# A change to a kernel

A Trainium2 kernel in raw Bass. Each change is traced through the code before it is run; then its result is given, and at the end why.

## The inputs

The reference program's inputs, by name, type and shape:

~~~text
L0_attn_x: float32 [16, 1024, 512]
L0_attn_Wq: float32 [512, 512]
L0_attn_bq: float32 [512]
L0_attn_Wk: float32 [512, 512]
L0_attn_bk: float32 [512]
L0_attn_Wv: float32 [512, 512]
L0_attn_bv: float32 [512]
L0_attn_Wo: float32 [512, 512]
L0_attn_bo: float32 [512]
L0_ffn_gate_w: float32 [8, 512]
L0_ffn_w1: float32 [8, 512, 512]
L0_ffn_b1: float32 [8, 512]
L0_ffn_w2: float32 [8, 512, 512]
L0_ffn_b2: float32 [8, 512]
~~~

## The kernel

This version passes the check below. Parts that the changes do not touch are left out, as marked.

~~~python
from contextlib import ExitStack
import numpy as np
import concourse.bass as bass
import concourse.mybir as mybir
F32 = mybir.dt.float32
F32R = mybir.dt.float32r
I32 = mybir.dt.int32
ALU = mybir.AluOpType
ACT = mybir.ActivationFunctionType
AXX = mybir.AxisListType.X
P = 128
HEADS, HD = 16, 32
D = HEADS * HD
KD = D // P
HPG = P // HD
TPB = 4
BT = TPB * P
E = 8
EH = E // 2
DH = D // 2
HW = DH + EH
LN_EPS = 1e-5
DEN_EPS = 1e-6
CAPACITY_FACTOR = 1.25
CREDIT = 2
NBANK = 6
CHUNKS = {(0, 0): [("Q", 0)], (0, 1): [("K", 0)], (0, 2): [("Q", 1)],
          (1, 0): [("K", 1)], (1, 1): [("Q", 2)], (1, 2): [("K", 2)],
          (2, 0): [("K", 3)], (2, 1): [("Q", 3)], (2, 2): [("V", 0)],
# ... lines 30 to 35 stand in the diff
    uses = []
    for kind, j in CHUNKS[c, n]:
        uses += [(kind, j)] if kind != "V" else [("V", (j, 0)), ("V", (j, 1))]
    return uses
def ring_uses():
    uses = []
    for c in range(TPB):
        last = c == TPB - 1
        uses += [("T", c)] + chunk_of(c, 0)
        uses += [("R", g) for g in range(KD)] * last
        uses += chunk_of(c, 1) + scores_of((c + 1) % TPB) + chunk_of(c, 2) + [("DEN", 0)] * (c == TPB - 2)
        uses += [("O", (c, 0)), ("O", (c, 1)), ("SKIP", c)] + [("SKIP", TPB)] * last
    return uses
def ring_uses_alone():
    uses = [("T", 0)]
    for c in range(TPB):
        if c < TPB - 1:
            uses += scores_of(c + 1) + [("T", c + 1)]
# ... lines 54 to 56 left out
BANK = {u: n % NBANK for n, u in enumerate(USES)}
assert len(USES) % NBANK == 0
def part_of(kind, place):
    if kind == "S":
        return "proj" if place[0] == 0 else "attn"
    return "attn" if kind in ("T", "O") else "proj"
def uses_of(parts):
    if parts == ("attn",):
# ... lines 65 to 68 left out
ALL = ("attn", "proj", "turn")
class Step:
    def __init__(self, i, off, parts, base):
        self.i, self.off, self.parts, self.base = i, off, parts, base
    def has(self, part):
        return part in self.parts
    def lin(self, k, off, c=0):
# ... lines 76 to 92 left out
    def __init__(self, handle, credit=0):
        self.handle, self.credit = handle, credit
    def at(self, n):
        n = n + self.credit
        assert not isinstance(n, int) or n > 0, "a wait that holds from the start"
        return n
CHOOSE_STEPS, SHIFTED = 20, 2
def attention(nc, ctx, io, n_blocks, keepers, capacity):
    z_all, ident, ones, keep, any_kept = (keepers[n] for n in ("z_all", "ident", "ones", "keep", "any_kept"))
    x_t = io["x"].rearrange("(n p) d -> n p d", p=P)
    x_feat = io["x_t"].rearrange("(k p) t -> p k t", p=P)
    moments_dram = nc.dram_tensor("moments_rows", (2, P, TPB, 2), F32, kind="Internal").ap()
    out_t = io["out"].rearrange("(n p) d -> n p d", p=P)
    def sb(name, shape, dt=F32):
        return ctx.enter_context(nc.sbuf_tensor(name, shape, dt))[:]
    def ps(name, shape):
        return ctx.enter_context(nc.psum_tensor(name, shape, F32))[:]
    def sem(name, credit=0):
        return Sem(ctx.enter_context(nc.semaphore(name)), credit)
# ... lines 112 to 116 left out
    x_in = sb("x_in", [P, KD, BT])
    x_rows = sb("x_rows", [P, P, TPB, 2])
    xt = [sb(f"xt_{h}", [P, KD, BT], F32R) for h in ("hi", "lo")]
    q_raw = sb("q_raw", [P, KD, BT])
    q_div = sb("q_div", [P, 2, KD, BT])
    k_t = sb("k_t", [P, 2, KD, BT])
    k_sum = sb("k_sum", [P, KD, BT])
    k_carry = sb("k_carry", [P, KD])
    e_tmp = sb("e_tmp", [P, 2, BT])
    v_tok = sb("v_tok", [P, TPB, D])
# ... lines 127 to 132 stand in the diff
    rden_high = sb("rden_high", [P, BT // 2], F32R)
    rden = sb("rden", [P, BT // 2], F32R)
    lo_rows = sb("lo_rows", [P, 1])
    causal = sb("causal", [P, P])
    diag_blocks = sb("diag_blocks", [P, P])
    head_cols = sb("head_cols", [P, 2, HD])
    spread = sb("spread", [P, 2, KD, P], F32R)
    bias = sb("bias", [P, 2, KD])
    bias_n = sb("bias_n", [P, 2, KD])
    bv_row = sb("bv_row", [P, D])
    bo_row = sb("bo_row", [P, D])
    bo_col = sb("bo_col", [P, KD])
    gw = sb("gw", [P, KD, E])
    gw_bo = sb("gw_bo", [P, KD, E])
    g_sum = sb("g_sum", [P, E])
    g_bo = sb("g_bo", [P, E])
# ... lines 149 to 151 left out
    std0 = sb("std0", [P, TPB])
    stats1 = sb("stats1", [P, TPB, 6])
    mv1 = sb("mv1", [P, TPB, 2])
    var1 = sb("var1", [P, TPB])
    rstd1 = sb("rstd1", [P, TPB])
    gate_x = sb("gate_x", [P, 2, TPB, E])
    gate_o = sb("gate_o", [P, TPB, E])
    order = sb("order", [P, E])
    count = sb("count", [P, 2, E])
    z_a = sb("z_a", [P, TPB, E])
# ... lines 162 to 169 stand in the diff
    def repeat(ap, n):
        return ap.unsqueeze(1).to_broadcast([ap.shape[0], n, ap.shape[1]])
    stages = {"wq_t": q_raw, "wk_t": k_t[:, 0], "wv_t": v_tok, "wo_t": k_t[:, 1], "wo": q_div[:, 0]}
    split_of = {"wq_t": w_q, "wk_t": w_k, "wv_t": w_v, "wo_t": w_o}
    SPLITS = list(split_of)
    spread_f = s_mask[:, 0:2]
    low = k_tok[:, 0:2 * KD * HPG].rearrange("p (s g j) -> p s g j", s=2, g=KD)
    w_load = {name: sem(f"load_{name}") for name in stages}
    ready = {name: sem(f"ready_{name}") for name in SPLITS}
    col_load, row_load, ident_set, const_set = (sem("col_load"), sem("row_load"), sem("ident_set"),
                                                sem("const_set"))
    bias_set, high_split, gate_sums, gate_split = (sem("bias_set"), sem("high_split"), sem("gate_sums"),
                                                   sem("gate_split"))
    COLS, ROWS, BIASES, CONSTS = 4 * 16, 2 * 16, 3, 22 + E
    READY = {"wq_t": 1, "wk_t": 1, "wv_t": 2, "wo_t": 4}
# ... lines 185 to 204 left out
    def split_high(act, name):
        act.wait_ge(w_load[name].handle, 16)
        stage, parts = weights(name)
        act.activation(parts[0], stage, ACT.Copy).then_inc(high_split.handle, 1)
    def split_low(dve, name):
        dve.wait_ge(high_split.handle, SPLITS.index(name) + 1)
        stage, parts = weights(name)
        dve.tensor_tensor(parts[1], stage, parts[0].bitcast(F32), ALU.subtract).then_inc(ready[name].handle, 1)
    def split_gates(dve, name, gates, n):
        w = split_of[name]
        dve.tensor_copy(gates_of(w[0]), gates).then_inc(gate_split.handle, 1)
        dve.wait_ge(gate_split.handle, n + 1)
        dve.tensor_tensor(gates_of(w[1]), gates, gates_of(w[0].bitcast(F32)), ALU.subtract
                          ).then_inc(ready[name].handle, 1)
    def set_biases(dve):
        dve.wait_ge(col_load.handle, COLS)
        dve.tensor_scalar(bias_n, bias, -1.0, None, ALU.mult).then_inc(bias_set.handle, 1)
        dve.wait_ge(bias_set.handle, 1)
        dve.tensor_scalar(bias, bias, 1.0, None, ALU.add).then_inc(bias_set.handle, 1)
        dve.tensor_tensor(gw_bo, gw, over(bo_col, E), ALU.mult).then_inc(bias_set.handle, 1)
    def set_from_constants(dve):
        dve.wait_ge(const_set.handle, CONSTS)
        dve.tensor_copy(spread, spread_f).then_inc(bias_set.handle, 1)
        dve.tensor_reduce(lo_rows, low.rearrange("p s g j -> p (s g j)"), AXX, ALU.add
                          ).then_inc(bias_set.handle, 1)
# ... lines 230 to 239 stand in the diff
        pe.wait_ge(w_load["wo"].handle, 16)
        pe.wait_ge(bias_set.handle, BIASES)
        pe.wait_ge(const_set.handle, CONSTS)
        for k in range(KD):
            for f in range(KD):
                pe.matmul(num_ps[:, 0, k * E:(k + 1) * E], stages["wo"][:, f, k * P:(k + 1) * P],
# ... lines 246 to 252 stand in the diff
        pool.memset(neg_half, -0.5).then_inc(const_set.handle, 1)
        pool.memset(ident, 0.0).then_inc(const_set.handle, 1)
        pool.wait_ge(const_set.handle, 2)
        pool.affine_select(out=ident, in_=ident, compare_op=ALU.not_equal, fill=1.0, base=0,
                           pattern=[[-1, P]], channel_multiplier=1).then_inc(ident_set.handle, 1)
    def set_constants(pool):
        n = [2]
        def link(ins):
            ins.then_inc(const_set.handle, 1)
            n[0] += 1
            pool.wait_ge(const_set.handle, n[0])
        link(pool.memset(ones, 1.0))
# ... lines 265 to 268 left out
        v = diag_blocks.rearrange("p (j e) -> p j e", j=HPG)
        link(pool.affine_select(out=v, in_=v, compare_op=ALU.is_ge, fill=0.0, base=0,
                                pattern=[[-HD, HPG], [0, HD]], channel_multiplier=1))
        link(pool.affine_select(out=v, in_=v, compare_op=ALU.is_ge, fill=0.0, base=HD - 1,
                                pattern=[[HD, HPG], [0, HD]], channel_multiplier=-1))
        link(pool.memset(head_cols, 0.0))
        for s in range(2):
            for h in range(2):
                row = 2 * HPG * s + HPG * h
                link(pool.tensor_copy(head_cols[:, s, row:row + HPG], v[:, :, 0]))
        link(pool.memset(kv_diag, 0.0))
        link(pool.memset(spread_f, 0.0))
        link(pool.memset(low, 0.0))
        for s in range(2):
            v = spread_f[:, s].rearrange("p g (j e) -> p g j e", j=HPG)
            for h in range(2):
                base = -(2 * HPG * s + HPG * h)
                link(pool.affine_select(out=v, in_=v, compare_op=ALU.not_equal, fill=1.0, base=base,
                                        pattern=[[-HD, KD], [-1, HPG], [0, HD]], channel_multiplier=1))
            link(pool.affine_select(out=low[:, s], in_=low[:, s], compare_op=ALU.not_equal, fill=-1.0,
                                    base=base, pattern=[[-HD, KD], [-1, HPG]], channel_multiplier=1))
        for e in range(E):
            link(pool.memset(order[:, e:e + 1], float(E - e)))
        assert n[0] == CONSTS
        pool.wait_ge(row_load.handle, ROWS)
    full = [sem(f"ring_full{k}") for k in range(NBANK)]
    free = [sem(f"ring_free{k}", CREDIT) for k in range(NBANK)]
    x_load = [sem(f"x_load{c}") for c in range(TPB)]
    xf_load, rows_out, rows_load = sem("xf_load"), sem("rows_out"), sem("rows_load")
    res_load = [sem(f"res_load{n}") for n in range(2)]
    stored = [sem(f"stored{n}", 16) for n in range(2)]
    x_stat, x_aggr, x_var, x_rstd, x_centred, x_normed = (sem("x_stat"), sem("x_aggr"), sem("x_var"),
                                                          sem("x_rstd"), sem("x_centred"), sem("x_normed"))
    xt_hi, xt_lo, phi_relu, phi_exp = sem("xt_hi"), sem("xt_lo"), sem("phi_relu"), sem("phi_exp")
# ... lines 303 to 309 stand in the diff
    waited = {e.engine: sem(f"waited_{n}") for n, e in enumerate((nc.sync, nc.vector, nc.gpsimd))}
    def give(eng, *sems):
        for s in sems:
            eng.sem_inc(s.handle, s.credit)
    base_m1 = [int(k < TPB) for k in range(NBANK)]
    base_0 = [a + b for a, b in zip(base_m1, per_bank(("proj", "turn")))]
    def base_at(t):
        return [a + b * t for a, b in zip(base_0, per_bank(ALL))]
    def run(eng, body, after_first=lambda: None):
        body(Step(0, -2, ("turn",), [0] * NBANK))
        after_first()
        body(Step(0, -1, ("proj", "turn"), base_m1))
        for t in range(n_blocks - 2):
            body(Step(0, t, ALL, base_at(t)))
        t = n_blocks - 2
        body(Step(0, t, ("attn", "proj"), base_at(t)))
        body(Step(0, t + 1, ("attn",), [a + b for a, b in zip(base_at(t), per_bank(("attn", "proj")))]))
    def kv_before(st, c, each=1):
        par = st.off % 2
        per = 2 * TPB - 1
        return st.i * (per * each) + (st.off // 2 * per + TPB * par + c) * each
    def first_tile(st, c):
# ... lines 332 to 337 stand in the diff
    half = KD * BT // 2
    scratch = [buf.rearrange("p k t -> p (k t)")[:, h * half:(h + 1) * half] for buf in (x_in, k_sum)
               for h in range(2)]
    top_scratch = e_tmp[:, 0]
    assert n_blocks * TPB * E <= half and n_blocks * TPB <= BT
    PARTS = [(0, (n_blocks - 1) * TPB), ((n_blocks - 1) * TPB, n_blocks * TPB)]
    def exponential(act, m):
        a, b = PARTS[m]
        act.wait_ge(chosen.handle, m * CHOOSE_STEPS + SHIFTED)
        act.activation(z_all[:, a:b], z_all[:, a:b], ACT.Exp).then_inc(exp_done.handle, 1)
    block = ctx.enter_context(nc.Block())
    @block.sync
    def _(sp):
# ... lines 351 to 365 left out
        def spread_moments(st):
# ... lines 367 to 372 left out
            rows = moments_dram[a % 2].rearrange("(o p) c s -> o (p c s)", o=1).to_broadcast([P, P * TPB * 2])
            sp.dma_start(x_rows.rearrange("q p c s -> q (p c s)"), rows).then_inc(rows_load.handle, 16)
# ... lines 375 to 388 left out
        def body(st):
            t = st.off
            if not st.has("attn"):
# ... lines 392 to 419 left out
    def _(pe):
        def turn_first(c):
            pe.wait_ge(free[c].handle, free[c].at(0))
            pe.wait_ge(x_normed.handle, x_normed.at(c + 1))
            for k in range(KD):
                mm = pe.transpose(ring[:, c, k * P:(k + 1) * P], x_tok[:, c, k * P:(k + 1) * P], ident)
            mm.then_inc(full[c].handle, 1)
        def project(st, kind, g):
# ... lines 428 to 432 left out
            for k in range(KD):
                for a, b in ((0, 0), (0, 1), (1, 0)):
                    mm = pe.matmul(bank, w[a][:, k, g * P:(g + 1) * P], xt[b][:, k, :],
                                   start=n == 0, stop=n == 3 * KD - 1)
                    n += 1
            mm.then_inc(full[BANK[u]].handle, 1)
        def two_halves(st, kind, c, rows, w):
            for h in range(2):
# ... lines 441 to 444 left out
                for k in range(KD):
                    for a, b in ((0, 0), (0, 1), (1, 0)):
                        mm = pe.matmul(bank[:, 0:HW], rows[a](k), w[b][:, k, h, :],
                                       start=n == 0, stop=n == 3 * KD - 1)
                        n += 1
                mm.then_inc(full[BANK[u]].handle, 1)
        def chunk(st, c, m):
            for kind, j in CHUNKS[c, m]:
                if j == 0 and not st.has("attn"):
                    name = f"w{kind.lower()}_t"
                    pe.wait_ge(ready[name].handle, ready[name].at(READY[name]))
# ... lines 456 to 459 left out
        def denominators(st):
# ... lines 461 to 464 left out
            for g in range(KD):
                for s in range(2):
                    mm = pe.matmul(bank[g * HD:(g + 1) * HD, 0:BT // 2], head_cols[:, s],
                                   k_sum[:, g, s * BT // 2:(s + 1) * BT // 2], start=s == 0, stop=s == 1,
                                   tile_position=(0, g * HD))
            mm.then_inc(full[BANK[u]].handle, 1)
        def spread_reciprocals(st):
            pe.wait_ge(rden_parts.handle, rden_parts.at(st.lin(1, st.off + 1, 1)))
            for g in range(KD):
# ... lines 474 to 476 left out
                for s in range(2):
                    mm = pe.matmul(bank[:, s * BT // 2:(s + 1) * BT // 2], spread[:, s, g, :], rden,
                                   start=True, stop=True)
                mm.then_inc(full[BANK[u]].handle, 1)
        def scores(st, off, c):
            par, t = off % 2, slice(c * P, (c + 1) * P)
            for u in scores_of(c):
                pe.wait_ge(free[BANK[u]].handle, st.claimed(u))
            for g in range(KD):
                if c == 0:
                    pe.wait_ge(free[BANK[("R", g)]].handle, st.freed(("R", g)))
                for j, u in enumerate(scores_of(c)):
                    rows = slice(j * HD, (j + 1) * HD)
                    mm = pe.matmul(ring[:, BANK[u], g * P:(g + 1) * P], k_t[rows, par, g, t], q_div[rows, par, g, t],
                                   start=True, stop=True, skip_group_check=True, tile_position=(j * HD, 0))
                    if g == KD - 1:
                        mm.then_inc(full[BANK[u]].handle, 1)
        def turn_keys(st, c):
            u = ("T", c)
            pe.wait_ge(free[BANK[u]].handle, st.claimed(u))
            bank = ring[:, BANK[u]]
            for g in range(KD):
                mm = pe.transpose(bank[:, g * P:(g + 1) * P], k_t[:, st.off % 2, g, c * P:(c + 1) * P], ident)
            mm.then_inc(full[BANK[u]].handle, 1)
        def from_state(st, c):
# ... lines 502 to 523 stand in the diff
                return
            pe.wait_ge(free[BANK[("T", c)]].handle, st.freed(("T", c)))
            for g in range(KD):
# ... lines 527 to 534 stand in the diff
            if not attn and not proj:
                for c in range(TPB):
                    turn_first(c)
                return
            for c in range(TPB):
                last = c == TPB - 1
                if attn and (proj or c == 0):
                    turn_keys(st, c)
                if c == 1 and not attn:
                    sum_gates(pe)
                if proj:
                    if c == 0 and not attn:
                        for k in range(TPB):
                            pe.wait_ge(free[k].handle, free[k].at(1))
                    elif c == 0:
                        pe.wait_ge(xt_lo.handle, xt_lo.at(TPB * (st.off + 1)))
                    chunk(st, c, 0)
                if last and proj:
                    spread_reciprocals(st)
                if proj:
                    chunk(st, c, 1)
                if attn:
                    if c == 0:
                        for k in banks_of("V"):
                            pe.wait_ge(free[k].handle, free[k].at(st.before(k)))
                    from_state(st, c)
                    from_tile(st, c)
                    add_state(st, c)
                if not last and attn:
                    scores(st, st.off, c + 1)
                if last and proj:
                    scores(st, st.off + 1, 0)
                if proj:
                    chunk(st, c, 2)
                if c == TPB - 2 and proj:
                    denominators(st)
                if not proj and not last:
                    turn_keys(st, c + 1)
                if attn:
                    pe.wait_ge(o_lo.handle, o_lo.at(st.lin(TPB, st.off, c + 1)))
                    two_halves(st, "O", c, [lambda k, h=h: o_t[h][:, k, :] for h in range(2)], w_o)
        pe.wait_ge(ident_set.handle, 1)
        run(pe, body)
        pe.wait_ge(chosen.handle, chosen.at(2 * CHOOSE_STEPS))
        for m in range(2):
            mm = pe.matmul(ring[:, 0, 0:E], ones, count[:, m], start=m == 0, stop=m == 1)
        mm.then_inc(counted.handle, 1)
    @block.scalar
    def _(act):
# ... lines 584 to 594 left out
            act.wait_ge(phi_relu.handle, phi_relu.at(n))
            act.activation(e_tmp[:, m], e_tmp[:, m], ACT.Exp, scale=-1.0).then_inc(phi_exp.handle, 1)
        def split_first_high(c):
            act.wait_ge(full[c].handle, full[c].at(1))
            act.activation(xt[0][:, :, c * P:(c + 1) * P], ring[:, c].rearrange("p (k t) -> p k t", k=KD),
                           ACT.Copy).then_inc(xt_hi.handle, 1)
        def split_x_high(st, c):
            act.wait_ge(full[BANK[("V", (c, 1))]].handle, st.filled(("V", (c, 1))))
            act.wait_ge(x_normed.handle, x_normed.at(TPB * (st.off + 2) + c + 1))
            t = slice(c * P, (c + 1) * P)
            act.activation(xt[0][:, :, t], x_in[:, :, t], ACT.Copy).then_inc(xt_hi.handle, 1)
# ... lines 606 to 615 stand in the diff
                    relu_exp(st, kind, j)
        def body(st):
            attn, proj, turns = (st.has(p) for p in ALL)
            if not attn and not proj:
                for c in range(TPB):
                    split_first_high(c)
                return
            for c in range(TPB):
                last = c == TPB - 1
                if attn:
                    u = ("T", c)
                    act.wait_ge(full[BANK[u]].handle, st.filled(u))
                    act.activation(k_tok, ring[:, BANK[u]], ACT.Copy).then_inc(free[BANK[u]].handle, 1)
                if last and turns:
                    split_x_high(st, 0)
                if c in (1, 2) and not attn:
                    split_high(act, ("wv_t", "wo_t")[c - 1])
                if proj:
                    chunk(st, c, 0)
                if last and turns:
                    split_x_high(st, 1)
                if proj:
                    chunk(st, c, 1)
                if last and turns:
                    split_x_high(st, 2)
                if c == 0 and not proj:
# ... lines 642 to 648 stand in the diff
                if c == TPB - 2 and proj:
                    u = ("DEN", 0)
                    act.wait_ge(full[BANK[u]].handle, st.filled(u))
                    act.activation(den, ring[:, BANK[u], 0:BT // 2], ACT.Copy,
                                   bias=DEN_EPS).then_inc(free[BANK[u]].handle, 1)
                    act.wait_ge(den_rec.handle, den_rec.at(st.lin(1, st.off + 1, 1)))
                    act.activation(rden_high, den, ACT.Copy).then_inc(rden_hi.handle, 1)
                if last and turns:
                    split_x_high(st, 3)
        def split_first():
# ... lines 659 to 665 left out
    def _(dve):
        def mask_scores(st, c):
            for j, u in enumerate(scores_of(c)):
                dve.wait_ge(full[BANK[u]].handle, st.filled(u))
                dve.tensor_tensor(s_mask[:, j], ring[:, BANK[u]].rearrange("p (g t) -> p g t", g=KD),
                                  repeat(causal, KD), ALU.mult).then_inc(free[BANK[u]].handle, 1)
        def phi(st, kind, g):
# ... lines 673 to 678 left out
            dve.scalar_tensor_tensor(out, bank, bias[:, m, g:g + 1], e_tmp[:, m], ALU.add, ALU.max).then_inc(free[BANK[u]].handle, 1)
        def key_sums(st, g):
# ... lines 681 to 685 left out
            dve.tensor_tensor_scan(k_sum[:, g], out, out, start, ALU.add, ALU.max).then_inc(k_scan.handle, 1)
            dve.wait_ge(k_scan.handle, k_scan.at(n))
            dve.tensor_copy(k_carry[:, g:g + 1], k_sum[:, g, BT - 1:BT]).then_inc(k_carried.handle, 1)
        def values(st, c):
            for h in range(2):
# ... lines 691 to 693 left out
                dve.tensor_tensor(v_tok[:, c, h * DH:(h + 1) * DH], bank[:, 0:DH],
                                  bv_row[:, h * DH:(h + 1) * DH], ALU.add)
# ... lines 696 to 703 left out
        def divide(st):
            for g in range(KD):
# ... lines 706 to 708 left out
                dve.tensor_tensor(q_div[:, (st.off + 1) % 2, g], bank, q_raw[:, g], ALU.mult).then_inc(free[BANK[u]].handle, 1)
        def normalise_first(c):
            if c == 0:
                dve.wait_ge(x_rstd.handle, x_rstd.at(1))
            dve.tensor_scalar(x_tok[:, c], x_tok[:, c], mv0[:, 0, c, 0:1], mv0[:, 0, c, 1:2],
                              ALU.subtract, ALU.mult).then_inc(x_normed.handle, 1)
        def split_first_low(c):
            dve.wait_ge(xt_hi.handle, xt_hi.at(c + 1))
            t = slice(c * P, (c + 1) * P)
            dve.tensor_tensor(xt[1][:, :, t], ring[:, c].rearrange("p (k t) -> p k t", k=KD),
                              xt[0].bitcast(F32)[:, :, t], ALU.subtract).then_inc(free[c].handle, 1)
        def split_x_low(st, c):
            dve.wait_ge(xt_hi.handle, xt_hi.at(TPB * (st.off + 2) + c + 1))
            t = slice(c * P, (c + 1) * P)
            dve.tensor_tensor(xt[1][:, :, t], x_in[:, :, t], xt[0].bitcast(F32)[:, :, t], ALU.subtract
                              ).then_inc(xt_lo.handle, 1)
        def moments(st, tiles):
            a = st.off + 2
            for c in tiles:
                dve.wait_ge(x_load[c].handle, x_load[c].at(st.lin(16, a, 16)))
                dve.bn_stats(stats[:, c], x_tok[:, c]).then_inc(x_stat.handle, 1)
            if tiles[0] == 0:
                dve.wait_ge(gx_done.handle, gx_done.at(st.lin(1, a - 1)))
            for c in tiles:
                dve.wait_ge(x_stat.handle, x_stat.at(st.lin(TPB, a, c + 1)))
                dve.sem_inc(waited[dve.engine].handle, 1)
                dve.bn_aggr(mv0[:, a % 2, c], stats[:, c]).then_inc(x_aggr.handle, 1)
        def residual(st, c):
            if c == 0:
                dve.wait_ge(z_done.handle, z_done.at(st.lin(1, st.off)))
            dve.wait_ge(res_bias.handle, res_bias.at(st.lin(TPB, st.off, c + 1)))
            for h in range(2):
                u = ("O", (c, h))
                dve.wait_ge(full[BANK[u]].handle, st.filled(u))
                bank = ring[:, BANK[u]]
                cols = slice(h * DH, (h + 1) * DH)
                dve.tensor_tensor(res[:, c % 2, cols], bank[:, 0:DH], res[:, c % 2, cols], ALU.add)
                dve.tensor_tensor(gate_o[:, c, h * EH:(h + 1) * EH], bank[:, DH:HW],
                                             g_bo[:, h * EH:(h + 1) * EH], ALU.add).then_inc(free[BANK[u]].handle, 1)
            dve.wait_ge(free[BANK[("O", (c, 1))]].handle, st.freed(("O", (c, 1))))
# ... lines 749 to 752 left out
        def choose(m, steps):
            a, b = PARTS[m]
            shape, n = [P, b - a, E], m * CHOOSE_STEPS
            z, top = z_all[:, a:b], top_scratch[:, 0:b - a]
            eq, key, left, picked = (w[:, 0:(b - a) * E].rearrange("p (t e) -> p t e", e=E) for w in scratch)
# ... lines 758 to 762 left out
            if 1 in steps:
                dve.tensor_tensor(z, z, top_wide, ALU.subtract).then_inc(chosen.handle, 1)
                dve.wait_ge(chosen.handle, n + 2)
            if 2 in steps:
                dve.wait_ge(exp_done.handle, m + 1)
                dve.tensor_reduce(top, z, AXX, ALU.add).then_inc(chosen.handle, 1)
# ... lines 769 to 793 left out
            if 11 in steps:
                dve.tensor_tensor(left, left, z, ALU.add).then_inc(chosen.handle, 1)
# ... lines 796 to 811 left out
            if 17 in steps:
                dve.tensor_tensor(picked, picked, eq, ALU.add).then_inc(chosen.handle, 1)
# ... lines 814 to 817 left out
            if 19 in steps:
                dve.tensor_reduce(count[:, m], picked.rearrange("p t e -> p e t"), AXX, ALU.add).then_inc(chosen.handle, 1)
                dve.wait_ge(chosen.handle, n + 20)
        def body(st):
            attn, proj, turns = (st.has(p) for p in ALL)
            if not attn:
                moments(st, range(TPB))
            if not attn and not proj:
# ... lines 826 to 830 left out
            for c in range(TPB):
                last = c == TPB - 1
                if c == 1 and not attn:
                    split_low(dve, "wv_t")
                    split_gates(dve, "wv_t", gw.rearrange("p k (h e) -> p (k h) e", h=2), 0)
                if c == 2 and not attn:
                    split_low(dve, "wo_t")
# ... lines 838 to 841 left out
                if c == 1 and attn and turns:
                    moments(st, (2, 3))
                if last and proj:
                    divide(st)
                if proj:
                    chunk(st, c, 1)
                if last and turns:
                    split_x_low(st, 0)
                    split_x_low(st, 1)
                if c == 0 and not proj:
                    dve.wait_ge(z_done.handle, z_done.at(st.lin(1, st.off)))
# ... lines 853 to 859 stand in the diff
                    mask_scores(st, c + 1)
                if last and proj:
                    mask_scores(st, 0)
                if last and turns:
                    split_x_low(st, 2)
                if c == 0 and attn and turns:
                    moments(st, (0, 1))
                if proj:
                    chunk(st, c, 2)
                    chunk_sums(st, c, 2)
# ... lines 870 to 879 left out
                if attn:
                    residual(st, c)
                if c == TPB - 2 and proj:
                    dve.wait_ge(rden_hi.handle, rden_hi.at(st.lin(1, st.off + 1, 1)))
                    dve.scalar_tensor_tensor(rden, rden_high.bitcast(F32), lo_rows, den,
                                             ALU.mult, ALU.add).then_inc(rden_parts.handle, 1)
# ... lines 886 to 893 left out
        give(dve, *free, o_lo, x1_stat)
# ... lines 895 to 898 left out
        dve.tensor_scalar(keep, ring[:, 0, 0:E], float(capacity), None, ALU.is_le).then_inc(chosen.handle, 1)
# ... lines 900 to 902 left out
    def _(pool):
        def rstds(st):
# ... lines 905 to 907 left out
            pool.tensor_scalar(var0[:, a % 2], mv0[:, a % 2, :, 1], LN_EPS, None, ALU.add).then_inc(x_var.handle, 1)
            pool.wait_ge(x_var.handle, x_var.at(st.lin(1, a, 1)))
            pool.tensor_tensor(mv0[:, a % 2, :, 1], var0[:, a % 2], neg_half, ALU.pow).then_inc(x_rstd.handle, 1)
        def normalise(st, c):
            n = TPB * (st.off + 1) + c + 1
            if c == 0:
                pool.wait_ge(xf_load.handle, xf_load.at(16 * KD * (st.off + 2)))
                pool.wait_ge(rows_load.handle, rows_load.at(16 * (st.off + 2)))
            x = x_in[:, :, c * P:(c + 1) * P]
            pool.tensor_tensor(x, x, repeat(x_rows[:, :, c, 0], KD), ALU.subtract).then_inc(x_centred.handle, 1)
            pool.wait_ge(x_centred.handle, x_centred.at(n))
            pool.tensor_tensor(x, x, repeat(x_rows[:, :, c, 1], KD), ALU.mult).then_inc(x_normed.handle, 1)
        def products(st, g):
# ... lines 921 to 926 stand in the diff
                n[0] += 1
                ins.then_inc(s.handle, 1)
                pool.wait_ge(s.handle, s.at(st.lin(per, off, n[0])))
            return link
        def gate_in(st):
            b = (st.off + 1) % 2
            link = linked(gx_link, st, st.off + 1, 3)
            pool.wait_ge(free[BANK[("V", (TPB - 1, 1))]].handle, st.freed(("V", (TPB - 1, 1))))
            pool.wait_ge(free[BANK[("V", (TPB - 1, 0))]].handle, st.freed(("V", (TPB - 1, 0))))
            link(pool.tensor_tensor(std0, var0[:, b], mv0[:, b, :, 1], ALU.mult))
            link(pool.tensor_tensor(gate_x[:, b], gate_x[:, b], over(std0, E), ALU.mult))
            link(pool.tensor_tensor(z_a, repeat(g_sum, TPB), over(mv0[:, b, :, 0:1], E), ALU.mult))
            pool.tensor_tensor(gate_x[:, b], gate_x[:, b], z_a, ALU.add).then_inc(gx_done.handle, 1)
        def logits(st):
# ... lines 941 to 946 left out
            link(pool.tensor_scalar(var1, mv1[:, :, 1], LN_EPS, None, ALU.add))
            link(pool.tensor_tensor(rstd1, var1, neg_half, ALU.pow))
            link(pool.tensor_tensor(z_b, repeat(g_sum, TPB), over(mv1[:, :, 0:1], E), ALU.mult))
            link(pool.tensor_tensor(z_b, gate_x[:, b], z_b, ALU.subtract))
            link(pool.tensor_tensor(z_b, z_b, gate_o, ALU.add))
            tiles = st.lin(TPB, st.off)
            link(pool.tensor_tensor(z_all[:, bass.ds(tiles, TPB), :], z_b, over(rstd1, E), ALU.mult))
# ... lines 954 to 959 left out
        def body(st):
            attn, proj, turns = (st.has(p) for p in ALL)
            if not attn and not proj:
                rstds(st)
                return
            for c in range(TPB):
                last = c == TPB - 1
                if proj:
                    chunk(st, c, 0)
                if attn:
                    pool.wait_ge(res_load[c % 2].handle, res_load[c % 2].at(st.lin(TPB // 2 * 16, st.off, (c // 2 + 1) * 16)))
                    pool.tensor_tensor(res[:, c % 2], res[:, c % 2], bo_row, ALU.add).then_inc(res_bias.handle, 1)
                if c == 1 and turns:
                    rstds(st)
                if c == 2 and turns:
                    normalise(st, 0)
# ... lines 976 to 981 stand in the diff
                    normalise(st, 2)
                    normalise(st, 3)
                if last and proj:
                    gate_in(st)
                if last and attn:
                    logits(st)
        def set_rest():
            set_constants(pool)
        give(pool, z_done, gx_done)
        set_identity(pool)
        run(pool, body, set_rest)
def experts(nc, io, n_blocks, keepers):
    wts, keep, any_kept, moments, ident = (keepers[n] for n in ("z_all", "keep", "any_kept", "moments", "ident"))
    out_b = io["out"].rearrange("(n c p) d -> n p c d", c=TPB, p=P)
    with ExitStack() as ctx:
        def sb(name, shape, dt=F32):
            return ctx.enter_context(nc.sbuf_tensor(name, shape, dt))[:]
        def sem(name, credit=0):
            return Sem(ctx.enter_context(nc.semaphore(name)), credit)
# ... lines 1001 to 1007 left out
        wt = sb("e_wt", [P, TPB, E])
# ... lines 1009 to 1011 left out
        pt = ctx.enter_context(nc.psum_tensor("e_pt", [P, TPB, 512], F32))[:]
        ph = ctx.enter_context(nc.psum_tensor("e_ph", [P, 2, 512], F32))[:]
        py = ctx.enter_context(nc.psum_tensor("e_py", [P, 2, 512], F32))[:]
        x1_load, w_load = sem("e_x1_load"), [sem(f"e_w_load{n}") for n in range(2)]
        copied, normed = sem("e_copied"), sem("e_normed")
        turned, turned_out = sem("e_turned"), sem("e_turned_out", CREDIT)
        h_full, h_out = sem("e_h_full"), sem("e_h_out", CREDIT)
        y_full, y_bias, y_added = sem("e_y_full"), sem("e_y_bias"), sem("e_y_added", 2 * TPB)
        out_store, passed = sem("e_out_store", 16), {e.engine: sem(f"e_passed{n}") for n, e in
# ... lines 1021 to 1024 left out
        def over_experts(eng, i, body):
            with eng.Fori(0, E // 2) as j:
                for n in range(2):
                    body(n, i * (E // 2) + j + 1, j * 2 + n, i * E + j * 2 + n)
# ... lines 1029 to 1035 left out
        def _(sp):
            def body(i):
# ... lines 1038 to 1052 left out
                sp.wait_ge(y_added.handle, y_added.at((i + 1) * (E * TPB)))
# ... lines 1054 to 1061 left out
        def _(dve):
            def body(i):
# ... lines 1064 to 1067 left out
                dve.tensor_tensor(wt, wts[:, tiles, :], keep.unsqueeze(1).to_broadcast([P, TPB, E]),
# ... lines 1069 to 1071 left out
                for c in range(TPB):
                    dve.tensor_scalar(norm[:, c], acc[:, c], mom[:, c, 0:1], mom[:, c, 1:2],
                                                   ALU.subtract, ALU.mult).then_inc(normed.handle, 1)
                def add(n, uses, e, idx):
                    for c in range(TPB):
# ... lines 1077 to 1081 left out
                        dve.tensor_tensor(y_b, py[:, c % 2], b2[:, n], ALU.add).then_inc(y_bias.handle, 1)
                        dve.wait_ge(y_bias.handle, y_bias.at(m + 1))
                        dve.sem_inc(passed[dve.engine].handle, 1)
                        dve.scalar_tensor_tensor(acc[:, c], y_b, wt[:, c, bass.ds(e, 1)], acc[:, c],
                                                               ALU.mult, ALU.add).then_inc(y_added.handle, 1)
                over_experts(dve, i, add)
# ... lines 1088 to 1090 left out
        def _(pe):
            def body(i):
                for c in range(TPB):
# ... lines 1094 to 1096 left out
                    for k in range(KD):
                        mm = pe.transpose(pt[:, c, k * P:(k + 1) * P], norm[:, c, k * P:(k + 1) * P], ident)
                    mm.then_inc(turned.handle, 1)
                def expert(n, uses, e, idx):
                    for g in range(KD):
# ... lines 1102 to 1105 left out
                        for k in range(KD):
                            mm = pe.matmul(ph[:, g % 2], w1[:, n, k, g * P:(g + 1) * P], xt[:, k],
                                           start=k == 0, stop=k == KD - 1)
                        mm.then_inc(h_full.handle, 1)
                    pe.wait_ge(h_out.handle, h_out.at((idx + 1) * KD))
                    for c in range(TPB):
                        pe.wait_ge(y_added.handle, y_added.at(idx * TPB + c - 1))
                        for g in range(KD):
                            mm = pe.matmul(py[:, c % 2], hid[:, g, c * P:(c + 1) * P], w2[:, n, g],
                                           start=g == 0, stop=g == KD - 1)
                        mm.then_inc(y_full.handle, 1)
# ... lines 1117 to 1119 left out
        def _(act):
            def body(i):
                for c in range(TPB):
                    act.wait_ge(turned.handle, turned.at(i * TPB + c + 1))
                    act.activation(xt[:, :, c * P:(c + 1) * P],
                                                    pt[:, c].rearrange("p (k t) -> p k t", k=KD), ACT.Copy).then_inc(turned_out.handle, 1)
# ... lines 1126 to 1132 left out
def program(nc, io, n_tok):
    n_tiles = n_tok // P
    with ExitStack() as keep:
        def sb(name, shape, dt=F32):
            return keep.enter_context(nc.sbuf_tensor(name, shape, dt))[:]
        keepers = {"z_all": sb("z_all", [P, n_tiles, E]), "moments": sb("moments", [P, n_tiles, 2]),
                   "ident": sb("ident", [P, P]), "ones": sb("ones", [P, P]),
                   "keep": sb("keep", [P, E]), "any_kept": sb("any_kept", [P, 1], I32)}
        with ExitStack() as ctx:
            attention(nc, ctx, io, n_tok // BT, keepers, int(CAPACITY_FACTOR * n_tok / E))
        nc.all_engine_barrier()
        experts(nc, io, n_tok // BT, keepers)
def kernel(L0_attn_x, L0_attn_Wq, L0_attn_bq, L0_attn_Wk, L0_attn_bk, L0_attn_Wv, L0_attn_bv, L0_attn_Wo,
           L0_attn_bo, L0_ffn_gate_w, L0_ffn_w1, L0_ffn_b1, L0_ffn_w2, L0_ffn_b2):
    import concourse.bacc as bacc
    from concourse.bass_utils import run_bass_kernel_spmd
# ... lines 1149 to 1155 stand in the diff
              "w2_t": np.asarray(L0_ffn_w2).transpose(0, 2, 1), "b2": L0_ffn_b2}
    arrays = {f"in_{name}": np.ascontiguousarray(a) for name, a in arrays.items()}
    nc = bacc.Bacc("TRN2", target_bir_lowering=False, num_devices=1)
    io = {name[3:]: nc.dram_tensor(name, a.shape, mybir.dt.from_np(a.dtype), kind="ExternalInput").ap()
          for name, a in arrays.items()}
    io["out"] = nc.dram_tensor("out", (n_tok, D), F32, kind="ExternalOutput").ap()
    program(nc, io, n_tok)
    results = run_bass_kernel_spmd(nc, [arrays], core_ids=[0])
    return results.results[0]["out"].reshape(x.shape)
~~~

## The check

Each version is built for the chip and then run in the instruction-level simulator with its race detector on. The run must end, and the outputs must be finite and agree with the reference within bounds. A version can fail by a data race, a semaphore race, a deadlock, NaN or inf, wrong values, a read of memory that it has not written, or a refusal by the build. The simulator fills memory that was never written with NaN and refuses most reads of bytes that still belong to an earlier tile.

## Change 1, to the kernel above

~~~diff
--- before.py
+++ after.py
@@ -30,6 +30,9 @@
           (3, 0): [("V", 1)], (3, 1): [("V", 2)], (3, 2): [("V", 3)]}
 PHIS = [use for place in sorted(CHUNKS) for use in CHUNKS[place] if use[0] != "V"]
 PRODUCTS = {max(("Q", g), ("K", g), key=PHIS.index): g for g in range(KD)}
+HEADS_OF_PASSES = [(g, j) for a in range(2) for h in range(2) for g in (2 * a, 2 * a + 1) for j in (2 * h, 2 * h + 1)]
+NUM_ROWS = [((2 * a + col // 2) * HPG + 2 * h + col % 2) * HD + e for h in range(2) for a in range(2)
+            for col in range(HPG) for e in range(HD)]
 def scores_of(c):
     return [("S", (c, j)) for j in range(HPG)]
 def chunk_of(c, n):
@@ -127,6 +130,7 @@
     k_tok = sb("k_tok", [P, D])
     s_mask = sb("s_mask", [P, HPG, KD, P])
     kv_diag = sb("kv_diag", [P, KD, P])
+    kv_new = sb("kv_new", [P, KD, HD])
     o_t = [sb(f"o_{h}", [P, KD, P], F32R) for h in ("hi", "lo")]
     res = sb("res", [P, 2, D])
     den = sb("den", [P, BT // 2])
@@ -162,8 +166,10 @@
     z_b = sb("z_b", [P, TPB, E])
     neg_half = sb("neg_half", [P, TPB])
     ring = ps("ring", [P, NBANK, 512])
-    num_ps = ps("num_ps", [P, KD, P])
-    kv_ps = ps("kv_ps", [P, 512])
+    num_ps = ps("num_ps", [P, 2, 512])
+    num = num_ps[:, :, 0:2 * P]
+    kv_ps = num_ps[:, 0, 2 * P:2 * P + KD * HD]
+    o_wide = [o.rearrange("p (h g) t -> p h (g t)", h=2) for o in o_t]
     def over(ap, n):
         ap = ap if len(ap.shape) == 3 else ap.unsqueeze(2)
         return ap.to_broadcast([ap.shape[0], ap.shape[1], n])
@@ -230,10 +236,10 @@
         dve.wait_ge(bias_set.handle, BIASES + 2)
     def set_gates(dve):
         dve.wait_ge(gate_sums.handle, 1)
-        split_gates(dve, "wo_t", num_ps.rearrange("p g t -> p (g t)")[:, 0:KD * E].rearrange(
+        split_gates(dve, "wo_t", num_ps[:, 0, 0:KD * E].rearrange(
             "p (k e) -> p k e", e=EH), 1)
-        dve.tensor_copy(g_sum, kv_ps[:, 0:E]).then_inc(ready["wo_t"].handle, 1)
-        dve.tensor_copy(g_bo, kv_ps[:, E:2 * E]).then_inc(ready["wo_t"].handle, 1)
+        dve.tensor_copy(g_sum, num_ps[:, 1, 0:E]).then_inc(ready["wo_t"].handle, 1)
+        dve.tensor_copy(g_bo, num_ps[:, 1, E:2 * E]).then_inc(ready["wo_t"].handle, 1)
         dve.wait_ge(ready["wo_t"].handle, READY["wo_t"])
     def sum_gates(pe):
         pe.wait_ge(col_load.handle, COLS)
@@ -246,7 +252,7 @@
                           gw[:, f, :], start=f == 0, stop=f == KD - 1)
         for m, g in enumerate((gw, gw_bo)):
             for f in range(KD):
-                mm = pe.matmul(kv_ps[:, m * E:(m + 1) * E], ones, g[:, f, :],
+                mm = pe.matmul(num_ps[:, 1, m * E:(m + 1) * E], ones, g[:, f, :],
                                start=f == 0, stop=f == KD - 1)
         mm.then_inc(gate_sums.handle, 1)
     def set_identity(pool):
@@ -303,7 +309,7 @@
     k_scan, k_carried, prod = sem("k_scan"), sem("k_carried"), sem("prod")
     den_rec, rden_hi, rden_parts = sem("den_rec"), sem("rden_hi"), sem("rden_parts")
     summed = sem("summed")
-    kv_done, kv_masked = sem("kv_done"), sem("kv_masked")
+    kv_done, kv_copied, kv_added = sem("kv_done"), sem("kv_copied"), sem("kv_added")
     o_hi, o_lo, res_bias = sem("o_hi"), sem("o_lo", CREDIT), sem("res_bias")
     x1_stat, x1_aggr = sem("x1_stat", CREDIT), sem("x1_aggr")
     gx_link, gx_done, z_link, z_done = sem("gx_link"), sem("gx_done", CREDIT), sem("z_link"), sem("z_done", CREDIT)
@@ -332,6 +338,9 @@
         return st.off % 2 == 0 and c == 0
     def last_tile(st, c):
         return st.off % 2 == 1 and c == TPB - 1
+    def num_at(g, j):
+        rows = (2 * (g % 2) + j % 2) * HD
+        return num_ps[rows:rows + HD, j // 2, g // 2 * P:(g // 2 + 1) * P], rows
     def phi_index(kind, g):
         return PHIS.index((kind, g))
     chosen, exp_done, counted = sem("chosen"), sem("exp_done"), sem("counted")
@@ -502,22 +511,22 @@
             pe.wait_ge(o_lo.handle, o_lo.at(st.lin(TPB, st.off, c)))
             if first_tile(st, c):
                 return
-            pe.wait_ge(kv_masked.handle, kv_masked.at(kv_before(st, c, HPG)))
-            for g in range(KD):
-                for j in range(HPG):
-                    pe.matmul(num_ps[j * HD:(j + 1) * HD, g], kv_diag[:, g, j * HD:(j + 1) * HD],
-                              q_div[:, st.off % 2, g, c * P:(c + 1) * P],
-                              start=g == 0, stop=False, skip_group_check=True, tile_position=(0, j * HD))
+            pe.wait_ge(kv_added.handle, kv_added.at(kv_before(st, c, HPG)))
+            for g, j in HEADS_OF_PASSES:
+                rows = slice(j // 2 * 2 * HD, (j // 2 + 1) * 2 * HD)
+                out, col = num_at(g, j)
+                pe.matmul(out, kv_diag[rows, g, j * HD:(j + 1) * HD],
+                          q_div[rows, st.off % 2, g, c * P:(c + 1) * P],
+                          start=g < 2, stop=False, skip_group_check=True, tile_position=(j // 2 * 2 * HD, col))
         def from_tile(st, c):
             for u in scores_of(c):
                 n = st.freed(u) if c else st.before(BANK[u]) + CREDIT
                 pe.wait_ge(free[BANK[u]].handle, n)
-            for g in range(KD):
-                for j in range(HPG):
-                    col = (g * HPG + j) * HD
-                    mm = pe.matmul(num_ps[j * HD:(j + 1) * HD, g], v_tok[:, c, col:col + HD],
-                                   s_mask[:, j, g], start=first_tile(st, c) and g == 0,
-                                   stop=g == KD - 1, skip_group_check=True, tile_position=(0, j * HD))
+            for g, j in HEADS_OF_PASSES:
+                head = (g * HPG + j) * HD
+                out, col = num_at(g, j)
+                mm = pe.matmul(out, v_tok[:, c, head:head + HD], s_mask[:, j, g], start=first_tile(st, c) and g < 2,
+                               stop=g >= 2, skip_group_check=True, tile_position=(0, col))
             mm.then_inc(summed.handle, 1)
         def add_state(st, c):
             if last_tile(st, c):
@@ -527,8 +536,7 @@
                 for j in range(HPG):
                     cols = slice((g * HPG + j) * HD, (g * HPG + j + 1) * HD)
                     mm = pe.matmul(kv_ps[j * HD:(j + 1) * HD, g * HD:(g + 1) * HD], k_tok[:, cols], v_tok[:, c, cols],
-                                   start=first_tile(st, c) and g == 0, stop=g == KD - 1, skip_group_check=True,
-                                   tile_position=(0, j * HD))
+                                   start=False, stop=True, skip_group_check=True, tile_position=(0, j * HD))
             mm.then_inc(kv_done.handle, 1)
         def body(st):
             attn, proj, turns = (st.has(p) for p in ALL)
@@ -606,10 +614,7 @@
         def keep_state(st, c):
             if not last_tile(st, c):
                 act.wait_ge(kv_done.handle, kv_done.at(kv_before(st, c) + 1))
-                for j in range(HPG):
-                    rows = slice(j * HD, (j + 1) * HD)
-                    act.activation(kv_diag[rows, :, rows], kv_ps[rows, 0:KD * HD].rearrange("p (g e) -> p g e", g=KD),
-                                   ACT.Copy).then_inc(kv_masked.handle, 1)
+                act.activation(kv_new, kv_ps.rearrange("p (g e) -> p g e", g=KD), ACT.Copy).then_inc(kv_copied.handle, 1)
         def chunk(st, c, m):
             for kind, j in CHUNKS[c, m]:
                 if kind != "V":
@@ -642,7 +647,7 @@
                     exponential(act, 0)
                 if attn:
                     act.wait_ge(summed.handle, summed.at(st.lin(TPB, st.off, c + 1)))
-                    act.activation(o_t[0], num_ps, ACT.Copy).then_inc(o_hi.handle, 1)
+                    act.activation(o_wide[0], num, ACT.Copy).then_inc(o_hi.handle, 1)
                     keep_state(st, c)
                 if proj:
                     chunk(st, c, 2)
@@ -853,7 +858,7 @@
                     choose(0, range(SHIFTED))
                 if attn:
                     dve.wait_ge(o_hi.handle, o_hi.at(st.lin(TPB, st.off, c + 1)))
-                    dve.tensor_tensor(o_t[1], num_ps, o_t[0].bitcast(F32), ALU.subtract).then_inc(o_lo.handle, 1)
+                    dve.tensor_tensor(o_wide[1], num, o_wide[0].bitcast(F32), ALU.subtract).then_inc(o_lo.handle, 1)
                 if proj:
                     chunk_sums(st, c, 1)
                 if not last and attn:
@@ -921,6 +926,17 @@
             pool.wait_ge(k_carried.handle, k_carried.at(st.lin(KD, st.off + 1, g + 1)))
             pool.wait_ge(free[BANK[("Q", g)]].handle, st.freed(("Q", g)))
             pool.tensor_tensor(k_sum[:, g], k_sum[:, g], q_raw[:, g], ALU.mult).then_inc(prod.handle, 1)
+        def keep_state(st, c):
+            if last_tile(st, c):
+                return
+            pool.wait_ge(kv_copied.handle, kv_copied.at(kv_before(st, c) + 1))
+            for j in range(HPG):
+                rows = slice(j * HD, (j + 1) * HD)
+                if first_tile(st, c):
+                    pool.tensor_copy(kv_diag[rows, :, rows], kv_new[rows]).then_inc(kv_added.handle, 1)
+                else:
+                    pool.tensor_tensor(kv_diag[rows, :, rows], kv_diag[rows, :, rows], kv_new[rows], ALU.add
+                                       ).then_inc(kv_added.handle, 1)
         def linked(s, st, off, per):
             n = [0]
             def link(ins):
@@ -976,6 +992,8 @@
                     normalise(st, 1)
                 if proj:
                     chunk(st, c, 1)
+                if attn:
+                    keep_state(st, c)
                 if proj:
                     chunk(st, c, 2)
                 if c == 2 and turns:
@@ -1149,7 +1167,7 @@
     x = np.asarray(L0_attn_x)
     n_tok = x.shape[0] * x.shape[1]
     arrays = {"x": x.reshape(n_tok, D), "x_t": x.reshape(n_tok, D).T, "wq_t": np.asarray(L0_attn_Wq).T, "wk_t": np.asarray(L0_attn_Wk).T,
-              "wv_t": np.asarray(L0_attn_Wv).T, "wo_t": np.asarray(L0_attn_Wo).T, "wo": np.asarray(L0_attn_Wo),
+              "wv_t": np.asarray(L0_attn_Wv).T, "wo_t": np.asarray(L0_attn_Wo).T[NUM_ROWS], "wo": np.asarray(L0_attn_Wo)[:, NUM_ROWS],
               "bq": L0_attn_bq, "bk": L0_attn_bk, "bv": L0_attn_bv, "bo": L0_attn_bo,
               "gate": np.asarray(L0_ffn_gate_w).T,
               "w1_t": np.asarray(L0_ffn_w1).transpose(0, 2, 1), "b1": L0_ffn_b1,
~~~

### Trace

1. Hunks, in order.
- Adds `HEADS_OF_PASSES` (16 pairs g, j) and the permutation `NUM_ROWS`.
- Adds SBUF `kv_new` [P, 4, 32], 512 bytes per partition.
- `num_ps` becomes two banks [P, 2, 512]; `num` is columns 0:256 of each; `kv_ps` is bank 0, columns 256:384; `o_wide` views `o_t`.
- `set_gates` and `sum_gates` move `g_sum` and `g_bo` to `num_ps[:, 1, 0:16]`.
- `kv_masked` is replaced by `kv_copied` and `kv_added`.
- `num_at` places head (g, j) in `num_ps`.
- `from_state` uses 64-row tiles; `from_state` and `from_tile` start on `g < 2`.
- `add_state` uses `start=False` throughout.
- ScalarE `keep_state` copies `kv_ps` to `kv_new`; the `o_hi` and `o_lo` producers read `num`.
- GpSimd gains `keep_state`, which copies or adds `kv_new` into `kv_diag`.
- The host permutes `wo_t` rows and `wo` columns.

2. PSUM space. `ring` takes 6 banks and `num_ps` 2, so 8 of 8, as before. The banks now hold different things. Before, `kv_ps` had a bank to itself. Now it shares bank 0 of `num_ps` with the h=0 half of `num`.

3. Layout. `num_at(g, j)` gives quadrant 2·(g%2) + j%2, bank j//2, column block g//2. `o_wide` maps bank h, block a to `o_t` index k = 2h + a. `NUM_ROWS` at (h, a, col) names head (2a + col//2)·4 + 2h + col%2, that is g = 2a + col//2 and j = 2h + col%2. Test with g=3, j=2: quadrant 2, bank 1, block 1. `NUM_ROWS` with h=1, a=1, col=2 gives (2+1)·4 + 2 + 0 = 14 = 3·4 + 2. The permutation matches. In `sum_gates` the columns of `wo` follow the same order, so the gate columns line up with the rows of `wo_t`.

4. Written-bits for `num`. The Trainium skill, "PSUM — Partial Sum Buffer", states that a start clears the bits of the whole bank on the quadrants written. The order is a=0: (0,0), (0,1), (1,0), (1,1) into bank 0, quadrants 0 to 3, then four into bank 1; these are all `g < 2`. So each bank × quadrant gets exactly one start. The a=1 matmuls find clear bits in columns 128:256 and overwrite. `from_tile` then accumulates, or starts itself on a first tile. The numerator is sound.

5. Written-bits for `kv_ps`. Each tile's starts on bank 0 cover all four quadrants and clear the bits of columns 256:384 too. `add_state` follows with `start=False`, and each (j, g) has its own quadrant and 32 columns, so it overwrites with this tile's K^T V alone. GpSimd accumulates instead. Nothing stale is added.

6. Row tiles in `from_state`. Bank 0 is written only by j = 0, 1 with row tile 0; bank 1 only by j = 2, 3 with row tile 64. Different row tiles land in different banks. `kv_diag[rows, g, j*32:(j+1)*32]` is 64×32, nonzero only in head j's 32 rows, with the rest zeroed by `link(pool.memset(kv_diag, 0.0))`. The column position `col` equals the output's first partition, which satisfies the tile-position rule.

7. Semaphore counts. `kv_before` with per = 7, for off=0: c=0 gives 0, c=1 gives 1, c=3 gives 3; for off=1, c=3 it gives 7. ScalarE waits for `kv_done` ≥ n+1 and adds 1 to `kv_copied`. GpSimd waits for `kv_copied` ≥ n+1 and adds 4 to `kv_added`. TensorE at the next tile waits for 4·(n+1): at off=0, c=1 that is 4, and at off=1, c=3 it is 28. Last tiles are skipped on all three engines alike. The counts agree. `kv_new` is written by ScalarE before GpSimd first reads it. The next write of `kv_new` sits behind `kv_done`, which on a non-first tile sits behind `kv_added`.

8. Does anything keep `add_state` away from the readers of `num`? TensorE runs `from_tile(st, c)`, whose last matmul does `mm.then_inc(summed.handle, 1)`, and then `add_state(st, c)`. The printed waits of `add_state` are only `pe.wait_ge(free[BANK[("T", c)]].handle, st.freed(("T", c)))`. That count comes from ScalarE's copy into `k_tok` at the top of tile c, which precedes its wait on `summed`. The loop head and the first lines are all printed, and there is no wait on `o_hi` or `o_lo`. Meanwhile ScalarE passes `act.wait_ge(summed.handle, ...)` and runs `act.activation(o_wide[0], num, ACT.Copy)`. That reads bank 0, columns 0:256, all 128 partitions. At step off=0, c=0 both come right after `from_tile`'s last matmul. TensorE's 16 matmuls write bank 0, columns 256:384, quadrants 0 to 3, while ScalarE reads the same bank. The same skill page states that two different engines on one bank × quadrant collide even at disjoint columns, and that colliding readers get wrong data. Nothing orders this pair. It is a PSUM bank conflict on the first attention tile, and on every tile except last tiles.

9. VectorE adds more pairs. `dve.tensor_tensor(o_wide[1], num, ...)` waits only on `o_hi`, then reads bank 0. ScalarE, after incrementing `o_hi`, waits on `kv_done` and reads `kv_ps` in bank 0. No wait on `o_lo` stands before that copy, so a ScalarE read and a VectorE read meet on one bank, and reads against reads are counted as collisions too. VectorE's read is also unordered against `add_state`.

10. The next tile's writes. `from_state` waits `o_lo.at(... c)`, which covers both readers of `num` from tile c−1. Its `kv_added` wait covers ScalarE's `kv_ps` read through `kv_copied`. On a first tile the previous tile was a last tile with no kv work, and that tile waited on `kv_added`. This direction is closed.

11. Setup. `sum_gates` writes both banks and then increments `gate_sums` once on its last matmul; `set_gates` waits for it. The two groups in bank 1 run one after the other, so the second start clears only bits and leaves `g_sum` intact. The later attention writes wait on the ring's `free` counts; the placement of `set_gates` is left out.

12. GpSimd operands. `kv_diag[rows, :, rows]` and `kv_new[rows]` are SBUF, start at the same partition, and have shape [32, 4, 32]; no PSUM operand is involved. The in-place add at tile c follows TensorE's read of `kv_diag` through `kv_done` and `kv_copied`. As for deadlock, GpSimd waits after `chunk(st, c, 1)` on work that TensorE issues right after its own chunk 1, and TensorE needs `kv_added` only at tile c+1. No cycle shows in the printed lines.

13. Weighing. The layout, written-bits, counts and operands hold. The fault is the sharing of bank 0. TensorE's `add_state` writes meet ScalarE's and VectorE's reads of `num` there with no semaphore between the writes and the reads, first at off=0, c=0, on every schedule. The bytes are disjoint, so a detector that tracked addresses only could let it through, but bank conflicts are among the failures checked. The expected result is a data race in PSUM.

Verdict before the run: it fails with a data race (chance of passing: 22 in 100).

### Result

The version failed with a data race.

~~~text
PsumBankConflict: PSUM bank conflict (core 0): Activation READ(num_ps) and the earlier PE WRITE(num_ps) both use PSUM bank 6, partitions 0-31, and nothing orders them: the earlier instruction is PE instruction #321 and engine Activation is only synchronized with PE instructions through #308.
Prior Instruction I-1935 :  PE Matmult out=[dt.float32@num_ps_set+352:[[1024, 32], [1, 32]]] in=[dt.float32@v_tok_set+384:[[2048, 128], [1, 32]], dt.float32@k_tok_set+384:[[512, 128], [1, 32]]] start_tensor_calc=False stop_tensor_calc=True tile_size=(128, 32) tile_position=(0, 0) 
Current Instruction I-22513 : ACT Activation wait:S[summed]>=1 out=[dt.float32r@o_hi_set:[[512, 128], [1, 512]]] in=[dt.float32@num_ps_set:[[1024, 128], [512, 2], [1, 256]], 0, 1, 0] func=ActivationFunctionType.Copy  update:S[o_hi]++1
~~~

## Trying a fix

Steps 8 and 9 found it: PE #321 is the `add_state` matmul for g=3, j=0 (256 + 96 = column 352), beyond the #308 that `summed` orders before ScalarE's read. `add_state` must wait for this tile's `o_lo`, which covers both readers of `num`.

~~~diff
--- before.py
+++ after.py
@@ -533,4 +533,5 @@
                 return
             pe.wait_ge(free[BANK[("T", c)]].handle, st.freed(("T", c)))
+            pe.wait_ge(o_lo.handle, o_lo.at(st.lin(TPB, st.off, c + 1)))
             for g in range(KD):
                 for j in range(HPG):
~~~

The count `c + 1` is reached after ScalarE's `o_hi` and VectorE's subtraction, so both reads of `num` precede `add_state`. ScalarE's read of `kv_ps` follows `kv_done`, hence VectorE's read too. The printed work ahead of `o_lo` needs only chunks and sums that TensorE has already issued, so no cycle appears. The remaining risk is a dependency in a left-out line, or a fault in the values that the conflict hid. Chance of passing: 86 in 100.

The patched version failed with a data race.

~~~text
RaceCondition: Serialization hazard (Pool instruction with Q7 core 2 reading SBUF partitions 32-47 then Pool instruction with Q7 core 0 reading SBUF partitions 32-47): the earlier instruction is Pool instruction #58 and engine Pool is only synchronized with Pool instructions through #55 when the current instruction issues; two Q7 cores both reading, or both writing, the same 16 SBUF partitions at the same time can corrupt data and hang the Pool engine (seen on trn2 hardware). Make the Pool engine wait for the earlier instruction's completion before it issues the current one.
Earlier instruction:
I-31633 :  PL TensorTensor wait:S[ring_free1]>=11 out=[dt.float32@k_sum_set:[[2048, 128], [1, 512]]] in=[dt.float32@k_sum_set:[[2048, 128], [1, 512]], dt.float32@q_raw_set:[[2048, 128], [1, 512]]] op=AluOpType.mult  update:S[prod]++1
Current instruction:
[cut]
~~~

### A second try, on top of the first

The PSUM conflict is gone; a second fault that it hid shows. Pool #58 is `products` for g=0 (no offset on `k_sum_set`), starting at partition 0, so core 2 reads partitions 32-47. The current instruction is cut; likely it is `keep_state` at j=1, whose `kv_new[rows]` starts at 32 and gives those partitions to core 0. Pool has waited only through #55: `kv_copied` says nothing of #58. The change's slices by `rows` set this off, and later full-height instructions would meet the slices in reverse. A repair can be waits on both sides, or operands that all start at partition 0. The latter closes both directions: accumulate `kv_new` in a full-height `kv_acc`, then write each g of `kv_diag` as `kv_acc` times `diag_blocks`.

~~~diff
--- before.py
+++ after.py
@@ -132,4 +132,5 @@
     kv_diag = sb("kv_diag", [P, KD, P])
     kv_new = sb("kv_new", [P, KD, HD])
+    kv_acc = sb("kv_acc", [P, KD, HD])
     o_t = [sb(f"o_{h}", [P, KD, P], F32R) for h in ("hi", "lo")]
     res = sb("res", [P, 2, D])
@@ -311,4 +312,5 @@
     summed = sem("summed")
     kv_done, kv_copied, kv_added = sem("kv_done"), sem("kv_copied"), sem("kv_added")
+    kv_summed = sem("kv_summed")
     o_hi, o_lo, res_bias = sem("o_hi"), sem("o_lo", CREDIT), sem("res_bias")
     x1_stat, x1_aggr = sem("x1_stat", CREDIT), sem("x1_aggr")
@@ -932,11 +934,13 @@
                 return
             pool.wait_ge(kv_copied.handle, kv_copied.at(kv_before(st, c) + 1))
-            for j in range(HPG):
-                rows = slice(j * HD, (j + 1) * HD)
-                if first_tile(st, c):
-                    pool.tensor_copy(kv_diag[rows, :, rows], kv_new[rows]).then_inc(kv_added.handle, 1)
-                else:
-                    pool.tensor_tensor(kv_diag[rows, :, rows], kv_diag[rows, :, rows], kv_new[rows], ALU.add
-                                       ).then_inc(kv_added.handle, 1)
+            if first_tile(st, c):
+                pool.tensor_copy(kv_acc, kv_new).then_inc(kv_summed.handle, 1)
+            else:
+                pool.tensor_tensor(kv_acc, kv_acc, kv_new, ALU.add).then_inc(kv_summed.handle, 1)
+            pool.wait_ge(kv_summed.handle, kv_summed.at(kv_before(st, c) + 1))
+            blocks = diag_blocks.rearrange("p (j e) -> p j e", j=HPG)
+            for g in range(KD):
+                pool.tensor_tensor(kv_diag[:, g].rearrange("p (j e) -> p j e", j=HPG), repeat(kv_acc[:, g], HPG),
+                                   blocks, ALU.mult).then_inc(kv_added.handle, 1)
         def linked(s, st, off, per):
             n = [0]
~~~

Every Pool operand in `keep_state` now starts at partition 0, so each core keeps its own 16 partitions. `KD` equals `HPG`, so `kv_added` still rises by 4 per tile, and `kv_summed` orders the sum before its four readers. Reuse of `kv_acc`, `kv_new` and `kv_diag` stays behind the chain through `kv_done` and `kv_copied`. Risks are 512 more bytes per partition, one more semaphore, and the mask's initial fill of one, which stands in a left-out line. Chance of passing: 85 in 100.

The patched version passed the check.

The pass confirms that the two patches together clear both reported faults in the simulator, with values within bounds; it was not run on a chip. It is a cure that gives up `add_state` overlapping the reads of `num` and the in-place add into `kv_diag`. The mask's fill was a guess at a left-out line. "needs only chunks and sums" is false: `split_x_high` also waits for GpSimd's `x_normed`.

## Why change 1 failed

The deciding rule is the one step 8 takes from the Trainium skill, "PSUM — Partial Sum Buffer". In the kernel before the change TensorE issued `add_state` just as early, but `kv_ps` was a tensor in a bank of its own, so neither engine's read of `num` could meet it.

The second fault has another rule. The Trainium skill, "GPSIMD Engine Reference", says that consecutive Pool instructions are no barrier between the Q7 cores. Cores are counted from the operand's start partition, so operands that start at different partitions can put two cores, both reading or both writing, on the same 16 partitions, which needs a completion wait or an explicit drain between the instructions. Before the change ScalarE wrote the slices of `kv_diag` in the loop, so that work brought no such Pool instructions.

On a chip (not run), overlapping accesses raise `PSUM_COLLISION` and can give wrong reads.

The trace in hindsight. Step 8 decided the first failure: it named the reported pair and the first attention tile. The message settles the doubt in step 13: the detector tracks banks, not only addresses. The conflicts of step 9 were not reported; in the patched version the wait on `o_lo` orders both.

Step 12 missed the second fault. It compared the start partitions of operands within one instruction, not with those of the Pool instructions before it, so step 13's "operands hold" is false.

Step 11 rested on the left-out placement of `set_gates`, and step 10 on the left-out body of `st.lin`. The patched version keeps the layout and bits of steps 3 to 6 and the counts of step 7, so its pass supports them, in the simulator only. The sliced GpSimd copies and adds were replaced, so their values were never checked.

To carry over. When a change packs a PSUM tensor into spare columns of another tensor's bank, list every engine's access to that bank by 32-partition quadrant. Check that any two accesses by different engines to one quadrant are ordered, two reads included. For a reader and the matmuls there, either the semaphore the reader waits on is incremented after the last matmul into the quadrant, not only the last matmul into the reader's own columns, or the later matmuls wait for the reader. When work moves to GpSimd, compare each operand's start partition with those of the Pool instructions around it.
